# Starting the first L1 query projection on TensorE inside the tail of the sparse-FFN stage, with the tail's weight and context splits reordered

A Trainium2 kernel in raw Bass, reviewed for correctness before it was run.

## The reference

~~~python
import numpy as np
import jax
import jax.numpy as jnp
def _softmax(x, axis=-1):
    return jax.nn.softmax(x, axis=axis)
def _gelu(x):
    return jax.nn.gelu(x, approximate=True)
def _silu(x):
    return jax.nn.silu(x)
def _sigmoid(x):
    return jax.nn.sigmoid(x)
def _layernorm(x, axis=-1, eps=1e-05):
    m = jnp.mean(x, axis=axis, keepdims=True)
    v = jnp.var(x, axis=axis, keepdims=True)
    return (x - m) / jnp.sqrt(v + eps)
def _scatter_add(tgt, idx, src, axis=0):
    return tgt.at[idx].add(src)
def _segment_sum(src, seg, n):
    return jax.ops.segment_sum(src, seg, n)
kernel_name = 'mk_xattn_ffn_d2_seqx_r8_8b9961'
def setup_inputs(seed: int=0):
    np.random.seed(seed)
    _w = jnp.asarray
    def _rec_inputs():
        import jax
        import jax.numpy as jnp
        _rk = jax.random.key(seed)
        x = -0.0003929 + 0.9999 * jax.random.normal(jax.random.fold_in(_rk, 1), (32, 64, 512), jnp.float32)
        _lenS = 64 - jax.random.randint(jax.random.fold_in(_rk, 7), (32,), 0, max(1, 64 // 4) + 1, jnp.int32)
        _lenS2 = 64 - jax.random.randint(jax.random.fold_in(_rk, 8), (32,), 0, max(1, 64 // 4) + 1, jnp.int32)
        _ctx_4096P = jax.random.normal(jax.random.fold_in(_rk, 11), (32, 16, 512), jnp.float32)
        _ctx_4096c = jax.random.dirichlet(jax.random.fold_in(_rk, 511), 0.3 * jnp.ones((16,), jnp.float32), (32, 64))
        _ctx_4096t = jnp.einsum('bsk,bkd->bsd', _ctx_4096c, _ctx_4096P)
        _ctx_4096t = _ctx_4096t * jax.lax.rsqrt(jnp.mean(jnp.square(_ctx_4096t)) + 1e-12) * 0.953939
        ctx_4096 = -5.78663e-05 + 0.999831 * (_ctx_4096t + 0.3 * jax.random.normal(jax.random.fold_in(_rk, 611), (32, 64, 512), jnp.float32))
        _validS = jnp.arange(64)[None, :] < _lenS[:, None]
        _validS2 = jnp.arange(64)[None, :] < _lenS2[:, None]
        _causal = jnp.tril(jnp.ones((64, 64), dtype=bool))
        mask_1x1xSxS2_ff0 = jnp.where(jnp.ones((1, 1, 64, 64), dtype=bool), 0.0, -1000000000.0).astype(jnp.float32)
        return (x, ctx_4096, mask_1x1xSxS2_ff0)
    x, ctx_4096, mask_1x1xSxS2_ff0 = _rec_inputs()
    def _L0_xattn_setup():
        import jax, jax.numpy as jnp
        import numpy as np
        EPS = 1e-06
        def rmsnorm(x, w):
            xf = x.astype(jnp.float32)
            var = jnp.mean(xf * xf, axis=-1, keepdims=True)
            return (xf * jax.lax.rsqrt(var + EPS)).astype(x.dtype) * w
        key = jax.random.key(seed)
        ks = jax.random.split(key, 6)
        B, T, S, Dt, Df = (4, 128, 72, 512, 512)
        text = jax.random.normal(ks[0], (B, T, Dt), dtype=jnp.float32)
        features = jax.random.normal(ks[1], (B, S, Df), dtype=jnp.float32)
        lim_q = float(np.sqrt(6.0 / (Dt + Df)))
        lim_k = float(np.sqrt(6.0 / (Df + Df)))
        Wq_w = jax.random.uniform(ks[2], (Df, Dt), minval=-lim_q, maxval=lim_q, dtype=jnp.float32)
        Wk_w = jax.random.uniform(ks[3], (Df, Df), minval=-lim_k, maxval=lim_k, dtype=jnp.float32)
        bq = 1.0 / np.sqrt(Dt)
        bk = 1.0 / np.sqrt(Df)
        Wq_b = jax.random.uniform(ks[4], (Df,), minval=-bq, maxval=bq, dtype=jnp.float32)
        Wk_b = jax.random.uniform(ks[5], (Df,), minval=-bk, maxval=bk, dtype=jnp.float32)
        fn_w = jnp.ones((Df,), dtype=jnp.float32)
        qn_w = jnp.ones((Df,), dtype=jnp.float32)
        kn_w = jnp.ones((Df,), dtype=jnp.float32)
        return {'text': text, 'features': features, 'Wq_w': Wq_w, 'Wq_b': Wq_b, 'Wk_w': Wk_w, 'Wk_b': Wk_b, 'fn_w': fn_w, 'qn_w': qn_w, 'kn_w': kn_w}
    _L0_xattn_all = _L0_xattn_setup()
    _L0_xattn_in = {k: v for k, v in _L0_xattn_all.items() if k in ('Wq_w', 'Wq_b', 'Wk_w', 'Wk_b', 'fn_w', 'qn_w', 'kn_w')}
    del _L0_xattn_all
    def _L0_ffn_setup():
        import jax, jax.numpy as jnp
        import numpy as np
        DIM = 512
        INTER = 1792
        SPARSITY = 32
        RANK = 16
        key = jax.random.key(seed)
        ks = jax.random.split(key, 5)
        B, T = (32, 1)
        x = jax.random.normal(ks[0], (B, T, DIM), dtype=jnp.float32)
        c1_w = jax.random.normal(ks[1], (RANK, DIM), dtype=jnp.float32) * (1.0 / np.sqrt(DIM))
        c2_w = jax.random.normal(ks[2], (INTER, RANK), dtype=jnp.float32) * (1.0 / np.sqrt(RANK))
        w1 = jax.random.normal(ks[3], (INTER, DIM), dtype=jnp.float32) * (1.0 / np.sqrt(DIM))
        w2t = jax.random.normal(ks[4], (INTER, DIM), dtype=jnp.float32) * (1.0 / np.sqrt(INTER))
        return {'x': x, 'c1_w': c1_w, 'c2_w': c2_w, 'w1': w1, 'w2t': w2t}
    _L0_ffn_all = _L0_ffn_setup()
    _L0_ffn_in = {k: v for k, v in _L0_ffn_all.items() if k in ('c1_w', 'c2_w', 'w1', 'w2t')}
    del _L0_ffn_all
    def _L1_xattn_setup():
        import jax, jax.numpy as jnp
        import numpy as np
        B, Q, K, D = (1, 128, 6404, 512)
        H, KVH, HD = (32, 8, 128)
        GROUPS = H // KVH
        EPS = 1e-05
        def _rmsnorm(x, w):
            xf = x.astype(jnp.float32)
            var = jnp.mean(xf * xf, axis=-1, keepdims=True)
            return (xf * jax.lax.rsqrt(var + EPS)).astype(x.dtype) * w
        key = jax.random.key(seed)
        ks = jax.random.split(key, 8)
        s = 0.02
        return {'hidden_states': jax.random.normal(ks[0], (B, Q, D), jnp.float32), 'cross_attention_states': jax.random.normal(ks[1], (B, K, D), jnp.float32), 'attention_mask': jnp.zeros((B, 1, Q, K), jnp.float32), 'Wq': jax.random.normal(ks[2], (H * HD, D), jnp.float32) * s, 'Wk': jax.random.normal(ks[3], (KVH * HD, D), jnp.float32) * s, 'Wv': jax.random.normal(ks[4], (KVH * HD, D), jnp.float32) * s, 'Wo': jax.random.normal(ks[5], (D, H * HD), jnp.float32) * s, 'q_norm_w': jnp.ones((HD,), jnp.float32), 'k_norm_w': jnp.ones((HD,), jnp.float32)}
    _L1_xattn_all = _L1_xattn_setup()
    _L1_xattn_in = {k: v for k, v in _L1_xattn_all.items() if k in ('Wq', 'Wk', 'Wv', 'Wo', 'q_norm_w', 'k_norm_w')}
    del _L1_xattn_all
    def _L1_ffn_setup():
        import jax, jax.numpy as jnp
        import numpy as np
        IN_F = 512
        OUT_F = 512
        N_CLUSTERS = 64
        THRESHOLD = 0.01
        TEMPERATURE = 0.1
        BATCH, SEQ = (4, 256)
        key = jax.random.key(seed)
        k1, k2, k3, k4, k5 = jax.random.split(key, 5)
        s = 1.0 / np.sqrt(IN_F)
        return {'input': jax.random.normal(k1, (BATCH, SEQ, IN_F), dtype=jnp.float32), 'weight': jax.random.normal(k2, (OUT_F, IN_F), dtype=jnp.float32) * s, 'bias': jax.random.uniform(k3, (OUT_F,), dtype=jnp.float32, minval=-s, maxval=s), 'centroids': jax.random.normal(k4, (N_CLUSTERS, IN_F), dtype=jnp.float32) * s, 'assignments': jax.random.randint(k5, (OUT_F,), 0, N_CLUSTERS, dtype=jnp.int32)}
    _L1_ffn_all = _L1_ffn_setup()
    _L1_ffn_in = {k: v for k, v in _L1_ffn_all.items() if k in ('weight', 'bias', 'centroids', 'assignments')}
    del _L1_ffn_all
    return {'x': x, 'ctx_4096': ctx_4096, 'mask_1x1xSxS2_ff0': mask_1x1xSxS2_ff0, 'L0_xattn_Wq_w': _L0_xattn_in['Wq_w'], 'L0_xattn_Wq_b': _L0_xattn_in['Wq_b'], 'L0_xattn_Wk_w': _L0_xattn_in['Wk_w'], 'L0_xattn_Wk_b': _L0_xattn_in['Wk_b'], 'L0_xattn_fn_w': _L0_xattn_in['fn_w'], 'L0_xattn_qn_w': _L0_xattn_in['qn_w'], 'L0_xattn_kn_w': _L0_xattn_in['kn_w'], 'L0_ffn_c1_w': _L0_ffn_in['c1_w'], 'L0_ffn_c2_w': _L0_ffn_in['c2_w'], 'L0_ffn_w1': _L0_ffn_in['w1'], 'L0_ffn_w2t': _L0_ffn_in['w2t'], 'L1_xattn_Wq': _L1_xattn_in['Wq'], 'L1_xattn_Wk': _L1_xattn_in['Wk'], 'L1_xattn_Wv': _L1_xattn_in['Wv'], 'L1_xattn_Wo': _L1_xattn_in['Wo'], 'L1_xattn_q_norm_w': _L1_xattn_in['q_norm_w'], 'L1_xattn_k_norm_w': _L1_xattn_in['k_norm_w'], 'L1_ffn_weight': _L1_ffn_in['weight'], 'L1_ffn_bias': _L1_ffn_in['bias'], 'L1_ffn_centroids': _L1_ffn_in['centroids'], 'L1_ffn_assignments': _L1_ffn_in['assignments']}
def reference(x, ctx_4096, mask_1x1xSxS2_ff0, L0_xattn_Wq_w, L0_xattn_Wq_b, L0_xattn_Wk_w, L0_xattn_Wk_b, L0_xattn_fn_w, L0_xattn_qn_w, L0_xattn_kn_w, L0_ffn_c1_w, L0_ffn_c2_w, L0_ffn_w1, L0_ffn_w2t, L1_xattn_Wq, L1_xattn_Wk, L1_xattn_Wv, L1_xattn_Wo, L1_xattn_q_norm_w, L1_xattn_k_norm_w, L1_ffn_weight, L1_ffn_bias, L1_ffn_centroids, L1_ffn_assignments):
    import jax
    import jax.numpy as jnp
    def _L0_xattn_ref(text, features, Wq_w, Wq_b, Wk_w, Wk_b, fn_w, qn_w, kn_w):
        import jax, jax.numpy as jnp
        import numpy as np
        EPS = 1e-06
        def rmsnorm(x, w):
            xf = x.astype(jnp.float32)
            var = jnp.mean(xf * xf, axis=-1, keepdims=True)
            return (xf * jax.lax.rsqrt(var + EPS)).astype(x.dtype) * w
        features_n = rmsnorm(features, fn_w)
        Q = jnp.einsum('btd,fd->btf', text, Wq_w) + Wq_b
        K = jnp.einsum('bsd,fd->bsf', features_n, Wk_w) + Wk_b
        Q = rmsnorm(Q, qn_w)
        K = rmsnorm(K, kn_w)
        scale = 1.0 / jnp.sqrt(jnp.asarray(K.shape[-1], dtype=Q.dtype))
        scores = jnp.einsum('btf,bsf->bts', Q, K) * scale
        attn = jax.nn.softmax(scores, axis=-1)
        attended = jnp.einsum('bts,bsf->btf', attn, features_n)
        return attended
    def _L0_ffn_ref(x, c1_w, c2_w, w1, w2t):
        import jax, jax.numpy as jnp
        import numpy as np
        DIM = 512
        INTER = 1792
        SPARSITY = 32
        RANK = 16
        B, T, M = x.shape
        xf = x.reshape(B * T, M)
        inter = xf @ c1_w.T @ c2_w.T
        n_blocks = INTER // SPARSITY
        blk = inter.reshape(B * T, n_blocks, SPARSITY)
        idx = jnp.argmax(blk, axis=-1) + jnp.arange(0, INTER, SPARSITY)
        w1_g = w1[idx]
        w2_g = w2t[idx]
        h = jax.nn.relu(jnp.einsum('bkm,bm->bk', w1_g, xf))
        out = jnp.einsum('bk,bkm->bm', h, w2_g)
        return out.reshape(B, T, M)
    def _L1_xattn_ref(hidden_states, cross_attention_states, attention_mask, Wq, Wk, Wv, Wo, q_norm_w, k_norm_w):
        import jax, jax.numpy as jnp
        import numpy as np
        B, Q, K, D = (1, 128, 6404, 512)
        H, KVH, HD = (32, 8, 128)
        GROUPS = H // KVH
        EPS = 1e-05
        def _rmsnorm(x, w):
            xf = x.astype(jnp.float32)
            var = jnp.mean(xf * xf, axis=-1, keepdims=True)
            return (xf * jax.lax.rsqrt(var + EPS)).astype(x.dtype) * w
        bsz, q_len, _ = hidden_states.shape
        kv_len = cross_attention_states.shape[1]
        q = (hidden_states @ Wq.T).reshape(bsz, q_len, H, HD).transpose(0, 2, 1, 3)
        k = (cross_attention_states @ Wk.T).reshape(bsz, kv_len, KVH, HD).transpose(0, 2, 1, 3)
        v = (cross_attention_states @ Wv.T).reshape(bsz, kv_len, KVH, HD).transpose(0, 2, 1, 3)
        q = _rmsnorm(q, q_norm_w)
        k = jnp.repeat(k, GROUPS, axis=1)
        v = jnp.repeat(v, GROUPS, axis=1)
        k = _rmsnorm(k, k_norm_w)
        scale = 1.0 / np.sqrt(HD)
        scores = jnp.einsum('bhqd,bhkd->bhqk', q, k) * scale
        scores = scores + attention_mask[:, :, :, :kv_len]
        probs = jax.nn.softmax(scores.astype(jnp.float32), axis=-1).astype(q.dtype)
        out = jnp.einsum('bhqk,bhkd->bhqd', probs, v)
        out = out.transpose(0, 2, 1, 3).reshape(bsz, q_len, H * HD)
        return out @ Wo.T
    def _L1_ffn_ref(input, weight, bias, centroids, assignments):
        import jax, jax.numpy as jnp
        import numpy as np
        IN_F = 512
        OUT_F = 512
        N_CLUSTERS = 64
        THRESHOLD = 0.01
        TEMPERATURE = 0.1
        BATCH, SEQ = (4, 256)
        shape = input.shape
        x = input.reshape(-1, shape[-1])
        dots = jax.nn.softmax(x @ centroids.T / TEMPERATURE, axis=-1)
        hits = dots > THRESHOLD
        query_sel = jnp.any(hits, axis=1)
        cluster_sel = jnp.any(hits, axis=0)
        row_sel = cluster_sel[assignments]
        dense = x @ weight.T + bias
        out = jnp.where(query_sel[:, None] & row_sel[None, :], dense, jnp.zeros((), dense.dtype))
        return out.reshape(*shape[:-1], -1)
    x = x + _L0_xattn_ref(_layernorm(x, axis=-1), ctx_4096, L0_xattn_Wq_w, L0_xattn_Wq_b, L0_xattn_Wk_w, L0_xattn_Wk_b, L0_xattn_fn_w, L0_xattn_qn_w, L0_xattn_kn_w)
    x = x + _L0_ffn_ref(_layernorm(x, axis=-1), L0_ffn_c1_w, L0_ffn_c2_w, L0_ffn_w1, L0_ffn_w2t)
    x = x + _L1_xattn_ref(_layernorm(x, axis=-1), ctx_4096, mask_1x1xSxS2_ff0, L1_xattn_Wq, L1_xattn_Wk, L1_xattn_Wv, L1_xattn_Wo, L1_xattn_q_norm_w, L1_xattn_k_norm_w)
    x = x + _L1_ffn_ref(_layernorm(x, axis=-1), L1_ffn_weight, L1_ffn_bias, L1_ffn_centroids, L1_ffn_assignments)
    return x
_drawn_inputs = setup_inputs
def setup_inputs(seed=0):
    import zlib
    import numpy as np
    out = dict(_drawn_inputs(seed))
    spreads = {'L0_xattn_fn_w': (1.0, 0.2),
     'L0_xattn_qn_w': (1.0, 0.2),
     'L0_xattn_kn_w': (1.0, 0.2),
     'L1_xattn_q_norm_w': (1.0, 0.6),
     'L1_xattn_k_norm_w': (1.0, 0.6)}
    factors = {'L0_xattn_Wq_b': 5.482, 'L0_xattn_Wk_b': 8.0, 'L1_ffn_bias': 3.62}
    for name, (base, spread) in spreads.items():
        noise = np.random.default_rng([zlib.crc32(name.encode()), seed]).standard_normal(out[name].shape)
        drawn = base * np.exp(spread * noise) if base else spread * noise
        out[name] = jnp.asarray(drawn.astype(out[name].dtype))
    for name, factor in factors.items():
        out[name] = (out[name] * factor).astype(out[name].dtype)
    return out
~~~

## The kernel before

This version passed the check below.

Parts that the change does not touch are left out, as marked.

~~~python
from contextlib import ExitStack
import numpy as np
import concourse.bass as bass
from concourse import mybir
F32 = mybir.dt.float32
F32R = mybir.dt.float32r
BF16 = mybir.dt.bfloat16
F16 = mybir.dt.float16
I32 = mybir.dt.int32
ALU = mybir.AluOpType
ACT = mybir.ActivationFunctionType
AX = mybir.AxisListType
P = 128
D = 512
KD = D // P
ROWS = 2048
S = 64
CHUNK = 512
TPC = CHUNK // P
NCH = ROWS // CHUNK
NT = ROWS // P
INTER = 1792
NI = INTER // P
QC = 448
NQ = INTER // QC
SPARSE = 32
BPQ = QC // SPARSE
RANK = 16
RK3 = 3 * 32
H = 32
KVH = 8
HD = 128
G = H // KVH
NCL = 64
LN_EPS = 1e-5
L0_EPS = 1e-6
L1_EPS = 1e-5
OFF = -3e38
MEAN = D ** -0.5
SHARED = KD * G * HD + KD * 2 * HD + G * D + KD * CHUNK
W1P = KD * INTER // 4
EXP_BITS = 0x7f800000
TINY = 2.0 ** -24
TOP = 2.0 ** 14
ACT_UP = 2.0 ** 10
FFN_UP = 2.0 ** 2
W1_TOP = 2.0 ** 3
SUM_DOWN = 2.0 ** -19
LOW_DOWN = 2.0 ** -16
KV_DOWN = 2.0 ** -24
PROB_UP = 2.0 ** 14
OUT_DOWN = 2.0 ** -14
KEY_UP = 2.0 ** 11
KEY_EPS = (KV_DOWN * KEY_UP) ** -2
# ... lines 55 to 58 left out
class Prep:
    def __init__(self, nc, ctx, mem):
        self.m = mem
        sem = lambda n: ctx.enter_context(nc.semaphore(n))
# ... lines 63 to 121 left out
def persistent(nc, ctx):
    m = Mem()
    sb = lambda n, s, d=F32: ctx.enter_context(nc.sbuf_tensor(n, s, d))
# ... lines 125 to 135 left out
    m.l1_q_in, m.l1_kv_in, m.l1_o_in = (ctx.enter_context(nc.semaphore(n)) for n in ("l1_wq_in", "l1_wkv_in", "l1_wo_in"))
    m.l1_c_in = [ctx.enter_context(nc.semaphore(f"l1_ctx{n}_in")) for n in range(2)]
    m.l1_const_in, m.s_wm = (ctx.enter_context(nc.semaphore(n)) for n in ("l1_const_in", "l1_wmax_steps"))
    m.l1_wqk = sb("l1_wqk", [P, HD])
    m.wtop, m.wpow, m.winv, m.wscale = sb("wtop", [P, 9]), sb("wpow", [P, 9]), sb("winv", [P, 9]), sb("wscale", [P, 9])
    m.s_wmT, m.s_ws = (ctx.enter_context(nc.semaphore(n)) for n in ("l1_wmax_ps", "l1_wscale_steps"))
    m.wqh_ok, m.wql_ok, m.wkvh_ok, m.wkvl_ok, m.s_cTh, m.s_cTl = (
        ctx.enter_context(nc.semaphore(n)) for n in ("l1_wq_hi_ok", "l1_wq_ok", "l1_wkv_hi_ok", "l1_wkv_ok", "l1_cT_hi_ok",
# ... lines 144 to 152 left out
    m.bank = [ctx.enter_context(nc.psum_tensor(f"bank{i}", [P, 512], F32)) for i in range(8)]
    return m
def l0_attention(nc, ctx, big_ctx, m, prep, fw, a):
    l0 = Mem()
    sb = lambda n, s, d=F32: ctx.enter_context(nc.sbuf_tensor("a0_" + n, s, d))
    a0_sems = []
    def sem(n):
        a0_sems.append(nc.alloc_semaphore("a0_" + n))
# ... lines 161 to 163 left out
    RING, F_RING = 4, 3
# ... lines 165 to 191 left out
    NP, PW = 7, NI * D // 7
# ... lines 193 to 195 left out
    big = big_ctx.enter_context(nc.sbuf_tensor("a0_big", [P, 4 * KD * D + 2 * KD * CHUNK + 2 * F_RING * D], F32R))
# ... lines 197 to 228 left out
    MAX_AT = {n: n - 1 for n in range(1, 5)}
    MAX2_AT = {n: n - 6 for n in range(6, 13)}
    SPLIT_AT = {n: n - 7 for n in range(7, 15)}
    C_AT = 6
    STAT_AT = {5 + t: t for t in range(TPC)}
    ROOT_AT = 9
    NORM_AT = {NT - 6 + t: t for t in range(TPC)}
    PREP_AT = {NT - 5 + t: t for t in range(TPC)}
    s_n0 = sem("first_rows_norm")
    LOAD_AT = {2: 2, 3: 3, 4: 0, 5: 1, 10: 2, 12: 3}
# ... lines 239 to 423 left out
    def act_steps(act, before_exps):
# ... lines 425 to 511 left out
        def body(n, first=False, ahead=True, project=True):
# ... lines 513 to 552 left out
            if n == C_AT:
                act.wait_ge(s_wmx, 13)
                act.activation(c1_raw, c1_raw, ACT.Copy, scale=w1_scale[:, 1:2]).then_inc(s_w1s, 1)
                act.wait_ge(s_w1s, 1)
                act.copy(fw.c1_hi[:, :, :], fw.c1_raw[:, :, :]).then_inc(ch_ok, 1)
# ... lines 558 to 561 left out
        for k in range(KD):
            act.wait_ge(wk_in[k // 2], 16)
            act.activation(w_hi[1][:, k, :], w_raw[1][:, k, :], ACT.Copy, scale=fnw_T[:, k:k + 1]).then_inc(wh_ok, 1)
        def split_wq(ks):
            act.wait_ge(wq_in[ks[0] // 2], 16)
# ... lines 567 to 583 left out
    def dve_steps(dve, before_last):
# ... lines 585 to 593 left out
        def rows_T(n):
            dve.wait_ge(s_xTh, n + 1)
            dve.tensor_tensor(xT_lo[:, :, :], blk(bxT), xT_hi[:, :, :], ALU.subtract).then_inc(s_xTl, 1)
        def key_bias(n):
            dve.wait_ge(s_k, n + 1)
            wait_features_root(dve, n)
            dve.scalar_tensor_tensor(kb[:, :], bk_bank[:, :], crs(n), bk, ALU.mult, ALU.add).then_inc(s_kb, 1)
        def query_bias(n):
            dve.wait_ge(s_q, n + 1)
            dve.tensor_tensor(qb[:, :], bq_bank[:, :], bq, ALU.add).then_inc(s_qb, 1)
        def scale_keys(n):
# ... lines 605 to 629 left out
        def first_body():
# ... lines 631 to 641 left out
            statistics(4)
        def body(n, first=False, ahead=True, project=True):
            if first:
                first_body()
# ... lines 646 to 767 left out
    def pe_steps(pe, filler):
        def rows_T(n):
            pe.wait_ge(s_xn, n + 1)
            for k in range(KD):
                ins = pe.transpose(bxT[:, k * P:(k + 1) * P], xn[:, k * P:(k + 1) * P], m.ident[:, :])
            ins.then_inc(s_xT, 1)
        def project_k(n, first=False, ks=range(KD)):
            if 0 in ks:
                pe.wait_ge(s_cTl, n + 1)
            for k in ks:
                if first:
# ... lines 779 to 781 left out
            if KD - 1 in ks:
                ins.then_inc(s_k, 1)
        def project_q(n, first=False):
            pe.wait_ge(s_xTl, n + 1)
            for k in range(KD):
                if first:
                    pe.wait_ge(wl_ok, KD + k + 1)
                ins = split_mm(pe, bq_bank[:, :], xT_hi[:, k, :], xT_lo[:, k, :], w_hi[0][:, k, :], w_lo[0][:, k, :],
                               k == 0, k == KD - 1)
            ins.then_inc(s_q, 1)
        def q_T(n):
            pe.wait_ge(s_qb, n + 1)
# ... lines 794 to 801 left out
        def attend(n):
# ... lines 803 to 805 left out
            row = bass.ts(n % F_RING, D)
            split_mm(pe, b_att[:, :], pT_hi[:, :], pT_lo[:, :], f_hi[:, row], f_lo[:, row], True, True).then_inc(s_att, 1)
        def body(n, first=False, ahead=True, project=True):
            if project and not first:
                project_k(n + 1)
# ... lines 811 to 884 left out
def weight_scales(dve, m, n, cols):
# ... lines 886 to 892 left out
    dve.wait_ge(m.s_ws, n * 5 + 4)
    dve.reciprocal(m.wscale[:, 0:cols], m.winv[:, 0:cols]).then_inc(m.s_ws, 1)
def largest_q(dve, m, r, n):
    dve.wait_ge(m.l1_q_in, 16 * (n + 1))
# ... lines 897 to 906 left out
def stage_l0_attention_sparse_ffn(nc, m, prep, fw, r, a):
    with ExitStack() as ctx:
        sb = lambda n, s, d=F32: ctx.enter_context(nc.sbuf_tensor("f0_" + n, s, d))
        sem = lambda n: ctx.enter_context(nc.semaphore("f0_" + n))
# ... lines 911 to 919 left out
        NH = NI // 2
        NP, EARLY = 7, 2
        PW = NI * D // NP
# ... lines 923 to 958 left out
        def _(sp):
# ... lines 960 to 972 left out
            def hidden_T(n, e):
                if n:
                    sp.wait_ge(s_og, 2 * (n - 1) + e + 1)
                sp.wait_ge(s_hh, n * NQ + 2 * e + 2)
                sp.dma_start_transpose(hT_hi[:, e * NH:(e + 1) * NH, :], h_hi[:, half_cols(e)]).then_inc(s_hT[e], 16)
                sp.wait_ge(s_hl, n * NQ + 2 * e + 2)
                sp.dma_start_transpose(hT_lo[:, e * NH:(e + 1) * NH, :], h_lo[:, half_cols(e)]).then_inc(s_hT[e], 16)
            def rows_T(k, t):
                at, rows = k * TPC + t, slice(t * P, (t + 1) * P)
                to_hi, to_lo = (m.xT1_hi, m.xT1_lo) if k == 3 else (m.xT_hi, m.xT_lo)
                if at:
                    sp.wait_ge(s_xT, 32 * at)
                if k != 3:
                    sp.wait_ge(s_h, (min(k, 3) * TPC + t + 1) * NQ)
                sp.wait_ge(s_xrh, at + 1)
                sp.dma_start_transpose(to_hi[:, :, rows], xr_hi[:, t, :]).then_inc(s_xT, 16)
                sp.wait_ge(s_xrl, at + 1)
                sp.dma_start_transpose(to_lo[:, :, rows], xr_lo[:, t, :]).then_inc(s_xT, 16)
            for n in range(NT):
                k, tiles = lo_at.get(n, (None, ()))
# ... lines 993 to 1022 left out
        def _(pool):
# ... lines 1024 to 1028 left out
            def rank_marks(n, q):
                pool.wait_ge(s_eq, n * NQ + q + 1)
                pool.tensor_tensor(rank[q % 2][:, :].rearrange("p (b s) -> p b s", s=SPARSE),
                                   eq[q % 2][:, :].rearrange("p (b s) -> p b s", s=SPARSE),
# ... lines 1033 to 1037 left out
            def hidden_lo(n, q):
                if n:
                    pool.wait_ge(s_hT[q // 2], 32 * n)
                pool.wait_ge(s_hh, n * NQ + q + 1)
                pool.tensor_tensor(h_lo[:, quarter(q)], h[:, quarter(q)], h_hi[:, quarter(q)], ALU.subtract).then_inc(s_hl, 1)
            def rows_lo(k, t):
                if k:
                    pool.wait_ge(s_xT, 32 * k * TPC)
                pool.wait_ge(s_xrh, k * TPC + t + 1)
                pool.tensor_tensor(xr_lo[:, t, :], m.xln[:, t, :], xr_hi[:, t, :], ALU.subtract).then_inc(s_xrl, 1)
# ... lines 1048 to 1076 left out
        def _(act):
            def split_w2(n):
                if n < EARLY:
                    act.wait_ge(l0.s_w2m, l0.w2_maxima + 7)
                    act.wait_ge(l0.s_q, NT)
                    act.wait_ge(l0.w2_in[n], 16 * (5 - n))
                elif n < EARLY + 3:
                    act.wait_ge(raw_in[min(n - EARLY, 1)], 16 if n == EARLY else 32)
                else:
                    act.wait_ge(l0.w2_in[n - 5], 16 * (11 - n))
                act.activation(raw[n], raw[n], ACT.Copy, scale=l0.w2_scale[:, 0:1]).then_inc(s_w2s, 1)
                act.wait_ge(s_w2s, n + 1)
                act.copy(w2_hi[:, n * PW:(n + 1) * PW], raw[n]).then_inc(wh_ok, 1)
            l0.act(act, lambda: split_w2(0))
            def low_hi(n):
                act.wait_ge(s_low, low_turn(n))
                act.activation(low[:, bass.ts(n % TPC, P)], low_bank[0:RK3, 0:P], ACT.Copy, scale=LOW_DOWN).then_inc(s_lowh, 1)
            def hidden_hi(n, q):
                if n:
                    act.wait_ge(s_hT[q // 2], 32 * n)
                act.wait_ge(s_hm, n * NQ + q + 1)
                act.copy(h_hi[:, quarter(q)], h[:, quarter(q)]).then_inc(s_hh, 1)
            def rows_norm(k):
# ... lines 1100 to 1103 left out
            def rows_hi(k):
                if k:
                    act.wait_ge(s_xT, 32 * k * TPC)
                act.wait_ge(prep.norm, passes[k][0] + 1)
                for t in range(TPC):
                    act.copy(xr_hi[:, t, :], m.xln[:, t, :]).then_inc(s_xrh, 1)
            act.wait_ge(s_low, 1)
            act.activation(low[:, :], first_low[0:RK3, :], ACT.Copy, scale=LOW_DOWN).then_inc(s_lowh, 1)
            split_w2(1)
            split_w2(2)
            for n in range(NT):
                c, t = n // TPC, n % TPC
                if n in norm_at:
                    rows_norm(norm_at[n])
                if n == 0:
                    split_w2(3)
                hidden_hi(n, 0)
                hidden_hi(n, 1)
                if TPC <= n + 1 < NT:
                    low_hi(n + 1)
                if n in norm_at:
                    rows_hi(norm_at[n])
                if n == 0:
                    split_w2(4)
                hidden_hi(n, 2)
                hidden_hi(n, 3)
                if n == 0:
                    split_w2(5)
                    split_w2(6)
            act.wait_ge(s_h, NT * NQ)
            act.wait_ge(m.s_ws, 5)
            for h_ in range(2):
                cols = slice(h_ * HD, (h_ + 1) * HD)
                ins = act.activation(m.wkv_hi[:, :, cols], r.kv[:, :, cols], ACT.Copy, scale=m.wscale[:, 1 + h_:2 + h_])
            ins.then_inc(m.wkvh_ok, 1)
            act.activation(m.cT0_hi, r.c, ACT.Copy, scale=m.wscale[:, 4:5]).then_inc(m.s_cTh, 1)
            for k in range(KD):
                act.activation(m.wq_hi[:, k, :], r.q[:, k, :], ACT.Copy, scale=m.wscale[:, 0:1]).then_inc(m.wqh_ok, 1)
        @block.vector
        def _(dve):
            blocks = lambda ap: ap.rearrange("p (b s) -> p b s", s=SPARSE)
            def find_max(n, q):
                e = n * NQ + q + 1
                inter = blocks(i_banks[q % 2][:, 0:QC])
                dve.wait_ge(s_i, e)
                dve.tensor_reduce(bmax[q % 2][:, :], inter, AX.X, ALU.max).then_inc(s_max, 1)
                dve.wait_ge(s_max, e)
                dve.tensor_tensor(blocks(eq[q % 2][:, :]), inter,
                                  bmax[q % 2][:, :].unsqueeze(2).broadcast_to([P, BPQ, SPARSE]),
                                  ALU.is_equal).then_inc(s_eq, 1)
            def select(n, q):
                e = n * NQ + q + 1
                rk = blocks(rank[q % 2][:, :])
                dve.wait_ge(s_rank, e)
                dve.tensor_reduce(rmax[q % 2][:, :], rk, AX.X, ALU.max).then_inc(s_hot, 1)
                dve.wait_ge(s_hot, 2 * e - 1)
                dve.tensor_tensor(rk, rk, rmax[q % 2][:, :].unsqueeze(2).broadcast_to([P, BPQ, SPARSE]),
                                  ALU.is_equal).then_inc(s_hot, 1)
                dve.wait_ge(s_hot, 2 * e)
                dve.wait_ge(s_h, e)
                if n:
                    dve.wait_ge(s_hl, e - NQ)
                dve.scalar_tensor_tensor(h[:, quarter(q)], h_bank(e - 1)[:, 0:QC], 0.0, rank[q % 2][:, :],
                                         ALU.max, ALU.mult).then_inc(s_hm, 1)
            def add_out(n):
                dve.wait_ge(s_og, 2 * (n + 1))
                xt = m.x[:, bass.ts(n, D)]
                dve.scalar_tensor_tensor(xt, o_banks[n % 2][:, :], fw.w_out[:, :], xt, ALU.mult, ALU.add).then_inc(s_x, 1)
            def low_lo(n, cols, from_bank):
                dve.wait_ge(s_lowh, low_turn(n))
                dve.scalar_tensor_tensor(low[32:64, cols], from_bank, LOW_DOWN, low[32:64, cols], ALU.mult,
                                         ALU.subtract).then_inc(s_lowl, 1)
# ... lines 1176 to 1220 left out
            dve.wait_ge(l0.s_x, NT)
            dve.wait_ge(l0.cl_ok, 3)
            find_max(0, 0)
            find_max(0, 1)
            for n in range(NT):
                c, t = n // TPC, n % TPC
                select(n, 0)
                select(n, 1)
                if TPC <= n + 1 < NT:
                    low_lo(n + 1, bass.ts((n + 1) % TPC, P), low_bank[32:64, 0:P])
                if n in stats_at:
                    k, tiles = stats_at[n]
                    p, cn, up = passes[k]
                    prep.dve_stats(dve, p, cn, tiles, up)
                next_weights(c, t, 0)
                if 2 <= n < NT - 1:
                    add_out(n - 1)
                find_max(n, 2)
                find_max(n, 3)
                if n == 1:
                    add_out(0)
                next_weights(c, t, 1)
                select(n, 2)
                select(n, 3)
                if n + 1 < NT:
                    find_max(n + 1, 0)
                    find_max(n + 1, 1)
            dve.wait_ge(m.wkvh_ok, 1)
            for h_ in range(2):
                cols = slice(h_ * HD, (h_ + 1) * HD)
                ins = dve.scalar_tensor_tensor(m.wkv_lo[:, :, cols], r.kv[:, :, cols], m.wscale[:, 1 + h_:2 + h_],
                                               m.wkv_hi[:, :, cols], ALU.mult, ALU.subtract)
            ins.then_inc(m.wkvl_ok, 1)
            dve.wait_ge(m.s_cTh, 1)
            dve.scalar_tensor_tensor(m.cT0_lo, r.c, m.wscale[:, 4:5], m.cT0_hi, ALU.mult, ALU.subtract).then_inc(m.s_cTl, 1)
            add_out(NT - 2)
            for k in range(KD):
                dve.wait_ge(m.wqh_ok, k + 1)
                ins = dve.scalar_tensor_tensor(m.wq_lo[:, k, :], r.q[:, k, :], m.wscale[:, 0:1], m.wq_hi[:, k, :], ALU.mult,
                                               ALU.subtract)
            ins.then_inc(m.wql_ok, 1)
            add_out(NT - 1)
        @block.tensor
        def _(pe):
            def block_scores(n, q):
                if q == 0:
                    pe.wait_ge(s_lowl, low_turn(n))
                if n or q >= 2:
                    pe.wait_ge(s_eq, n * NQ + q - 1)
                pe.matmul(i_banks[q % 2][:, 0:QC], low[:, bass.ts(n % TPC, P)], c2st[:, quarter(q)], start=True,
                          stop=True).then_inc(s_i, 1)
            def hidden(n, q):
                e, rows = n * NQ + q, bass.ts(n % TPC, P)
                if n >= TPC and q == 0:
                    pe.wait_ge(s_xT, 32 * (n - TPC + 1))
                if e >= 3 and e != 5:
                    pe.wait_ge(s_hm, e - 3 if 6 <= e <= 8 else e - 2)
                elif e == 1:
                    pe.wait_ge(s_lowl, 1)
                for k in range(KD):
                    ins = split_mm(pe, h_bank(e)[:, 0:QC], m.xT_hi[:, k, rows], m.xT_lo[:, k, rows],
                                   w1_hi[:, k, quarter(q)], w1_lo[:, k, quarter(q)], k == 0, k == KD - 1)
                ins.then_inc(s_h, 1)
            def low_rank(n):
                rows = bass.ts(n % TPC, P)
                pe.wait_ge(s_xT, 32 * (n - TPC + 1))
                if n > TPC:
                    pe.wait_ge(s_lowl, low_turn(n) - 1)
                for k in range(KD):
                    ins = split_mm(pe, low_bank[0:RK3, 0:P], c1_hi[:, k, :], c1_lo[:, k, :], m.xT_hi[:, k, rows],
                                   m.xT_lo[:, k, rows], k == 0, k == KD - 1)
                ins.then_inc(s_low, 1)
            def out_half(n, e):
                pe.wait_ge(s_hT[e], 32 * (n + 1))
                if n >= 2 and e == 0:
# ... lines 1296 to 1354 left out
            first_out_half(1)
            hidden(2, 0)
            block_scores(2, 0)
            block_scores(2, 1)
            out_half(1, 0)
            for n in range(2, NT - 1):
                if n > 2:
                    hidden(n, 0)
                hidden(n, 1)
                if n == NT - 2:
                    weight_max_T(0)
                if n + 1 >= TPC:
                    low_rank(n + 1)
                out_half(n - 1, 1)
                block_scores(n, 2)
                block_scores(n, 3)
                if n == NT - 2:
                    weight_max_T(1)
                hidden(n, 2)
                hidden(n, 3)
                block_scores(n + 1, 0)
                block_scores(n + 1, 1)
                if n == NT - 2:
                    pe.wait_ge(m.s_ws, 1)
                out_half(n, 0)
            n = NT - 1
            hidden(n, 0)
            hidden(n, 1)
            block_scores(n, 2)
            block_scores(n, 3)
            hidden(n, 2)
            hidden(n, 3)
            out_half(n - 1, 1)
            out_half(n, 0)
            out_half(n, 1)
            pe.wait_ge(s_xT, 32 * len(passes) * TPC)
        return l0.sems
def stage_l1_attention_gated_ffn(nc, m, prep, r, a, done_sems):
    p0 = NCH
    with ExitStack() as ctx:
        sb = lambda n, s, d=F32: ctx.enter_context(nc.sbuf_tensor("a1_" + n, s, d))
        sem = lambda n: ctx.enter_context(nc.semaphore("a1_" + n))
        bank = m.bank
        NB = TPC * 2
        q_raw, kv_raw, o_raw = r.q, r.kv, r.o
        craw = [r.c, m.craw1]
        wq_hi, wq_lo, wkv_hi, wkv_lo = m.wq_hi, m.wq_lo, m.wkv_hi, m.wkv_lo
        second_wo = r.c.rearrange("p k f -> p (k f)").bitcast(F16).rearrange("p (w k f) -> p w k f", w=2, k=G)
        wo_hi, wo_lo = [m.wo_hi, second_wo[:, 0, :, :]], [m.wo_lo, second_wo[:, 1, :, :]]
        xT_hi = [m.xT_hi, m.xT1_hi] + [sb(f"xT_hi{c}", [P, KD, CHUNK], F16) for c in range(2, NCH)]
        xT_lo = [m.xT_lo, m.xT1_lo] + [sb(f"xT_lo{c}", [P, KD, CHUNK], F16) for c in range(2, NCH)]
        xr_hi, xr_lo = sb("xr_hi", [P, TPC, D], F16), sb("xr_lo", [P, TPC, D], F16)
        cT_hi = [m.cT0_hi] + [sb(f"cT_hi{c}", [P, KD, CHUNK], F16) for c in range(1, NCH)]
        cT_lo = [m.cT0_lo] + [sb(f"cT_lo{c}", [P, KD, CHUNK], F16) for c in range(1, NCH)]
        qr_hi, qr_lo = sb("qr_hi", [P, TPC, G * HD], F16), sb("qr_lo", [P, TPC, G * HD], F16)
        qT_hi, qT_lo = sb("qT_hi", [P, 2, TPC * G, S], F16), sb("qT_lo", [P, 2, TPC * G, S], F16)
        qss = sb("qss", [P, 2, TPC, 2])
        v_hi, v_lo = ([sb(f"v_{w}{e}", [P, TPC, HD], F16) for e in range(2)] for w in ("hi", "lo"))
        kn = sb("kn", [P, TPC, HD])
        kT_hi, kT_lo = sb("kT_hi", [P, TPC * P], F16), sb("kT_lo", [P, TPC * P], F16)
        kn_hi, kn_lo = sb("kn_hi", [P, TPC * P], F16), sb("kn_lo", [P, TPC * P], F16)
        p_hi, p_lo = ([sb(f"p_{w}{u}", [P, NB * S], F16) for u in range(2)] for w in ("hi", "lo"))
        prob = [sb(f"prob{u}", [P, NB * S]) for u in range(2)]
        pT_hi = [sb(f"pT_hi{u}", [P, NB * S], F16) for u in range(2)]
        pT_lo = [sb(f"pT_lo{u}", [P, NB * S], F16) for u in range(2)]
        oT_hi, oT_lo = sb("oT_hi", [P, TPC * G, P], F16), sb("oT_lo", [P, TPC * G, P], F16)
        squares = oT_lo[:, :, :].bitcast(BF16)
        squares_beside = kn_hi[:, :].bitcast(BF16).rearrange("p (h f) -> p h f", h=G)
        mask = sb("mask", [P, S])
# ... lines 1424 to 1464 left out
        gsb = lambda n, s, d=F32: ctx.enter_context(nc.sbuf_tensor("f1_" + n, s, d))
        gsem = lambda n: ctx.enter_context(nc.semaphore("f1_" + n))
# ... lines 1467 to 1522 left out
        def _(sp):
# ... lines 1524 to 1552 left out
            def load_q(n):
                sp.wait_ge(wql_ok, n)
                sp.dma_start(q_raw[:, :, :], a.l1_wq[n]).then_inc(q_in, 16)
            def load_kv(n):
# ... lines 1557 to 1561 left out
            def load_ctx(c):
                sp.wait_ge(s_cTl, c - 1)
                sp.dma_start(craw[c % 2][:, :, :], a.ctxT[c]).then_inc(c_in[c % 2], 16)
            def rows_T(k, tiles=range(TPC)):
                c = rows_of[k]
                for t in tiles:
                    rows = slice(t * P, (t + 1) * P)
                    sp.wait_ge(s_rh, k * TPC + t + 1)
                    sp.dma_start_transpose(xT_hi[c][:, :, rows], xr_hi[:, t, :]).then_inc(s_rT, 16)
                    sp.wait_ge(s_rl, k * TPC + t + 1)
                    sp.dma_start_transpose(xT_lo[c][:, :, rows], xr_lo[:, t, :]).then_inc(s_rT, 16)
            load_ctx(2)
            sp.wait_ge(prep.shift, p0 + 3)
# ... lines 1575 to 1580 left out
            for g in range(KVH):
                for c in range(NCH):
# ... lines 1583 to 1615 left out
                    if (g, c) == (0, 3):
                        sp.wait_ge(s_cTl, 4)
                        sp.dma_start(gw_raw[:, :, :], a.l1_w).then_inc(gw_in, 16)
                    if (g, c) == (0, 1):
# ... lines 1620 to 1636 left out
        def _(pool):
# ... lines 1638 to 1655 left out
            def rows_lo(k, tiles=range(TPC)):
                if k:
                    pool.wait_ge(s_rT, rows_ready(k - 1))
                for t in tiles:
                    pool.wait_ge(s_rh, k * TPC + t + 1)
                    pool.tensor_tensor(xr_lo[:, t, :], m.xln[:, t, :], xr_hi[:, t, :], ALU.subtract).then_inc(s_rl, 1)
            def body(c, g, fresh=False, ahead=True):
                i = g * NCH + c
                add_mask(i, 0)
# ... lines 1665 to 1726 left out
        def _(act):
            def split_q(n):
                act.wait_ge(s_ws, n * 5 + 5)
                act.activation(wq_hi[:, :, :], q_raw, ACT.Copy, scale=wscale[:, 0:1]).then_inc(wqh_ok, 1)
            def split_kv(n):
                act.wait_ge(s_kv, n * NCH * 2)
# ... lines 1733 to 1736 left out
            def split_o(n):
                act.wait_ge(s_x, (n - 1 if holds(n * NCH - 1) else n) * NCH * TPC + 1)
                act.activation(wo_hi[n % 2][:, :, :], o_raw, ACT.Copy, scale=wscale[:, 3:4]).then_inc(woh_ok, 1)
            def split_ctx(c):
                if c > 1:
                    act.wait_ge(c_in[c % 2], 48)
                act.activation(cT_hi[c][:, :, :], craw[c % 2][:, :, :], ACT.Copy, scale=ctx_scale(c)).then_inc(s_cTh, 1)
            def query(n, t):
                act.wait_ge(s_q, n * TPC + t + 1)
                if n and t == 0:
                    act.wait_ge(s_qT, queries_turned(n - 1) if n > 1 else first_turned)
                    act.wait_ge(s_qve, n + 1 if n > 1 else 1)
                if n == 1 and t == 2:
                    act.wait_ge(s_qve, 2)
                    act.wait_ge(s_qT, queries_turned(0))
                act.activation(qr_hi[:, t, :], q_banks[t][:, :], ACT.Copy, scale=SUM_DOWN).then_inc(s_qact, 1)
                for h in range(G):
                    scratch = squares_beside[:, h, :] if t == TPC - 1 and holds(n - 2) else squares[:, t * G + h, :]
# ... lines 1755 to 1785 left out
            def split_gated():
                act.wait_ge(s_gm, 7)
                act.activation(cent_hi, cent_raw, ACT.Copy, scale=gscale[:, 1:2]).then_inc(gwh_ok, 1)
                act.activation(gw_hi, gw_raw[:, :, :], ACT.Copy, scale=gscale[:, 0:1]).then_inc(gwh_ok, 1)
            def outputs(i, u, halves=range(2)):
                act.wait_ge(s_pv, i * 2 + u + 1)
# ... lines 1792 to 1803 left out
            def rows_hi(k, p, tiles=range(TPC)):
# ... lines 1805 to 1807 left out
                for t in tiles:
                    if k == 1:
                        act.wait_ge(s_rT, tile_ready(0, max(t, 2)))
                    act.copy(xr_hi[:, t, :], m.xln[:, t, :]).then_inc(s_rh, 1)
            def body(c, g, fresh=False, ahead=True):
                i = g * NCH + c
                if c == 0 and not fresh:
# ... lines 1815 to 1856 left out
            def bias_rows(n):
                act.wait_ge(s_hit, (n // TPC + 1) * 4 - 1)
                if n not in bias_first and n >= TPC:
                    act.wait_ge(s_b, bias_at[spare_of[n]])
                act.activation(chosen_bias(n), bias, ACT.Copy, scale=row_sel[:, n:n + 1]).then_inc(s_y, 1)
            def last_step():
                exps(last, 0)
# ... lines 1864 to 1897 left out
        def _(dve):
# ... lines 1899 to 1910 left out
            def query_eps(n):
                dve.wait_ge(s_ws, n * 5 + 5)
                dve.tensor_tensor(wsq[:, :], wscale[:, 0:4], wscale[:, 0:4], ALU.mult).then_inc(s_gain, 1)
            def query_eps2(n):
                dve.wait_ge(s_gain, n * 3 + 1)
# ... lines 1916 to 1926 left out
            def split_ctx(c):
                dve.wait_ge(s_cTh, c + 1)
                dve.scalar_tensor_tensor(cT_lo[c][:, :, :], craw[c % 2][:, :, :], ctx_scale(c), cT_hi[c][:, :, :],
                                         ALU.mult, ALU.subtract).then_inc(s_cTl, 1)
            def split_q(n):
                dve.wait_ge(wqh_ok, n + KD)
                dve.scalar_tensor_tensor(wq_lo[:, :, :], q_raw, wscale[:, 0:1], wq_hi[:, :, :], ALU.mult,
                                         ALU.subtract).then_inc(wql_ok, 1)
            def split_kv(n):
                dve.wait_ge(wkvh_ok, n + 1)
# ... lines 1937 to 1941 left out
            def split_o(n):
                dve.wait_ge(woh_ok, n + 1)
                dve.scalar_tensor_tensor(wo_lo[n % 2][:, :, :], o_raw, wscale[:, 3:4], wo_hi[n % 2][:, :, :], ALU.mult,
                                         ALU.subtract).then_inc(wol_ok, 1)
            def add_out(c, i, t, banks=o_banks):
                dve.wait_ge(s_o, i * TPC + t + 1)
                xt = m.x[:, bass.ts(c * TPC + t, D)]
# ... lines 1949 to 2095 left out
            def chosen_half(h, cols):
                dve.wait_ge(s_t, NT + h)
                dve.copy_predicated(m.x[:, bass.ts(NT - 1, D)][:, cols], col_bank[:, cols].bitcast(I32),
                                    z[NT - 1][:, cols]).then_inc(s_out, 1)
            def body(c, g, fresh=False, ahead=True):
                i = g * NCH + c
                first_step = fresh and c == 0
# ... lines 2103 to 2337 left out
        def _(pe):
            def weight_max_T(n):
                for w in range(4):
                    ins = pe.transpose(wmax_bank[:, w * P:(w + 1) * P], wtop2_b[:, w, :], ident16[:, :])
                ins.then_inc(s_wmT, 1)
            def query(c, n, t, weights=None, fresh=None, first=False):
                query_waits(n, t, weights, fresh, first)
                query_part(c, t, range(KD)).then_inc(s_q, 1)
            def query_part(c, t, parts):
                rows = slice(t * P, (t + 1) * P)
                for k in parts:
                    ins = split_mm(pe, q_banks[t][:, :], xT_hi[c][:, k, rows], xT_lo[c][:, k, rows],
                                   wq_hi[:, k, :], wq_lo[:, k, :], k == 0, k == KD - 1)
                return ins
            def query_waits(n, t, weights=None, fresh=None, first=False):
                if t == 0 and weights is not None:
                    pe.wait_ge(wql_ok, weights + 1)
                if t == 2 and not first:
                    pe.wait_ge(s_x, (n - 1) * TPC + (0 if holds(n - 2) else 1))
# ... lines 2357 to 2438 left out
            def dense(n):
                dense_part(n, range(KD)).then_inc(s_d, 1)
            def body(c, g, fresh=False, ahead=True):
                i = g * NCH + c
                cn = (c + 1) % NCH
# ... lines 2444 to 2450 left out
                if first_step:
                    query(1, 1, 1)
                    query_waits(1, 2)
                    query_part(1, 2, range(0, 2))
                scores(i, 1)
                if first_step:
                    query_part(1, 2, range(2, KD)).then_inc(s_q, 1)
                if not ahead and c == 1:
                    pe.wait_ge(s_gm, 2)
# ... lines 2460 to 2469 left out
                if fresh:
                    pe.wait_ge(s_cTl, c + 2)
                held = holds(i - 1)
                keys_values(cn, i + 1, range(0, TPC if held else 3), kv_weights)
# ... lines 2474 to 2515 left out
                pe.wait_ge(s_x, last * TPC + 4)
                dense(6)
                pe.wait_ge(s_x, last * TPC + 5)
                dense(7)
                logits(2)
                pe.wait_ge(s_ge, 2)
                prep.pe_transpose(pe, pf + 3, fourth_T)
                pe.wait_ge(s_t, 6)
                dense(8)
                logits(3)
                pe.wait_ge(s_t, 7)
                dense(9)
                pe.wait_ge(s_t, 8)
                dense_part(10, range(0, 3))
                pe.wait_ge(s_hit, NCH * 4 - 2)
                pe.wait_ge(const_ok, 3)
                pe.wait_ge(s_ge, 3)
                for n in range(NT):
                    ins = pe.matmul(cnt_bank[0:NCL, 0:1], hits[:, n, :], ones_bf[:, :], start=n == 0, stop=n == NT - 1)
                ins.then_inc(s_cnt, 1)
                dense_part(10, range(3, KD)).then_inc(s_d, 1)
                dense_part(11, range(0, 1))
                pe.wait_ge(s_cl, 1)
                pe.wait_ge(member_ok, 2)
                pe.matmul(col_bank[:, :], cl_sel[:, :], member, start=True, stop=True).then_inc(s_col, 1)
                dense_part(11, range(1, KD)).then_inc(s_d, 1)
                dense(12)
                for n in range(13, NT - 1):
                    pe.wait_ge(s_t, n - 4)
                    dense(n)
                pe.wait_ge(s_t, NT - 5)
                for cols, into in zip(half_columns, half_banks):
                    dense_part(NT - 1, range(KD), cols, into).then_inc(s_d, 1)
            query(0, 0, 0, 0, first=True)
            query(0, 0, 1, 0, first=True)
            pe.wait_ge(s_cTl, 1)
            keys_values(0, 0, range(TPC), 0, first_kv)
            query(0, 0, 2, 0, first=True)
            query(0, 0, 3, 0, first=True)
            run(pe, body)
            last_step()
def network(nc, a):
    with ExitStack() as ctx:
        m = persistent(nc, ctx)
        prep = Prep(nc, ctx, m)
        r = Mem()
        cut = [0, KD * G * HD, KD * (G + 2) * HD, KD * (G + 2) * HD + G * D, SHARED]
        r.q, r.kv, r.o, r.c = (m.shared[:, lo:hi].rearrange("p (k f) -> p k f", k=KD) for lo, hi in zip(cut, cut[1:]))
        with ExitStack() as early:
            fw = Mem()
            sb = lambda n, s, d=F32R: early.enter_context(nc.sbuf_tensor(n, s, d))
            fw.w1_hi, fw.w1_lo = m.w16[:, 0:KD * INTER], m.w16[:, KD * INTER:2 * KD * INTER]
            fw.w_out = sb("w_out", [P, 1], F32)
            fw.c1_raw, fw.c2_raw = sb("c1_raw", [P, KD, RK3], F32), sb("h", [P, INTER], F32)
            fw.c1_hi, fw.c1_lo = sb("c1_hi", [P, KD, RK3], F16), sb("c1_lo", [P, KD, RK3], F16)
            fw.c2st = sb("c2st", [RK3, INTER])
            a0_sems = stage_l0_attention_sparse_ffn(nc, m, prep, fw, r, a)
        stage_l1_attention_gated_ffn(nc, m, prep, r, a, a0_sems)
def kernel(**inputs):
    import concourse.bacc as bacc
    from concourse.bass_utils import run_bass_kernel_spmd
    given = {n: np.asarray(v) for n, v in inputs.items()}
    def blocks(w, *lead):
        return w.reshape(*lead, -1, P, w.shape[-1]).swapaxes(-3, -2)
    ctx_rows = given["ctx_4096"].reshape(ROWS, D)
    wk = given["L1_xattn_Wk"].T.reshape(D, KVH, HD)
    wv = given["L1_xattn_Wv"].T.reshape(D, KVH, HD)
# ... lines 2583 to 2612 left out
    for name, v in laid.items():
        v = np.ascontiguousarray(v)
        arrays[f"in_{name}"] = v
        a.__dict__[name] = nc.dram_tensor(f"in_{name}", v.shape, mybir.dt.from_np(v.dtype), kind="ExternalInput").ap()
    a.out = nc.dram_tensor("out_x", (ROWS, D), F32, kind="ExternalOutput").ap()
# ... lines 2618 to 2621 left out
~~~

## The change

TensorE has idle time at the end of the sparse-FFN stage while it waits for the last hidden tile to be transposed. The change fills that time with the first L1 query tile: `wq_hi` products for k = 0 and 1 before `out_half(NT-1, 0)`, then the `wq_lo` products and all of k = 2 after `out_half(NT-1, 1)`. The open sum stays in `bank[2]`, and the L1 stage adds only k = 3. ScalarE and VectorE split `wq` before the first context chunk so that the operands arrive in time.

~~~diff
--- before.py
+++ after.py
@@ -1135,11 +1135,11 @@
             for h_ in range(2):
                 cols = slice(h_ * HD, (h_ + 1) * HD)
                 ins = act.activation(m.wkv_hi[:, :, cols], r.kv[:, :, cols], ACT.Copy, scale=m.wscale[:, 1 + h_:2 + h_])
             ins.then_inc(m.wkvh_ok, 1)
-            act.activation(m.cT0_hi, r.c, ACT.Copy, scale=m.wscale[:, 4:5]).then_inc(m.s_cTh, 1)
             for k in range(KD):
                 act.activation(m.wq_hi[:, k, :], r.q[:, k, :], ACT.Copy, scale=m.wscale[:, 0:1]).then_inc(m.wqh_ok, 1)
+            act.activation(m.cT0_hi, r.c, ACT.Copy, scale=m.wscale[:, 4:5]).then_inc(m.s_cTh, 1)
         @block.vector
         def _(dve):
             blocks = lambda ap: ap.rearrange("p (b s) -> p b s", s=SPARSE)
             def find_max(n, q):
@@ -1250,16 +1250,16 @@
                 cols = slice(h_ * HD, (h_ + 1) * HD)
                 ins = dve.scalar_tensor_tensor(m.wkv_lo[:, :, cols], r.kv[:, :, cols], m.wscale[:, 1 + h_:2 + h_],
                                                m.wkv_hi[:, :, cols], ALU.mult, ALU.subtract)
             ins.then_inc(m.wkvl_ok, 1)
-            dve.wait_ge(m.s_cTh, 1)
-            dve.scalar_tensor_tensor(m.cT0_lo, r.c, m.wscale[:, 4:5], m.cT0_hi, ALU.mult, ALU.subtract).then_inc(m.s_cTl, 1)
-            add_out(NT - 2)
             for k in range(KD):
                 dve.wait_ge(m.wqh_ok, k + 1)
                 ins = dve.scalar_tensor_tensor(m.wq_lo[:, k, :], r.q[:, k, :], m.wscale[:, 0:1], m.wq_hi[:, k, :], ALU.mult,
                                                ALU.subtract)
             ins.then_inc(m.wql_ok, 1)
+            add_out(NT - 2)
+            dve.wait_ge(m.s_cTh, 1)
+            dve.scalar_tensor_tensor(m.cT0_lo, r.c, m.wscale[:, 4:5], m.cT0_hi, ALU.mult, ALU.subtract).then_inc(m.s_cTl, 1)
             add_out(NT - 1)
         @block.tensor
         def _(pe):
             def block_scores(n, q):
@@ -1384,10 +1384,22 @@
             block_scores(n, 3)
             hidden(n, 2)
             hidden(n, 3)
             out_half(n - 1, 1)
+            l1_rows, l1_query = slice(0, P), bank[2]
+            pe.wait_ge(s_hm, NT * NQ - 2)
+            pe.wait_ge(s_xT, 32 * (4 * TPC + 1))
+            pe.wait_ge(m.wqh_ok, 2)
+            for k in range(2):
+                pe.matmul(l1_query[:, :], m.xT_hi[:, k, l1_rows], m.wq_hi[:, k, :], start=k == 0, stop=False)
+                pe.matmul(l1_query[:, :], m.xT_lo[:, k, l1_rows], m.wq_hi[:, k, :], start=False, stop=False)
             out_half(n, 0)
             out_half(n, 1)
+            pe.wait_ge(m.wql_ok, 1)
+            for k in range(2):
+                pe.matmul(l1_query[:, :], m.xT_hi[:, k, l1_rows], m.wq_lo[:, k, :], start=False, stop=False)
+            split_mm(pe, l1_query[:, :], m.xT_hi[:, 2, l1_rows], m.xT_lo[:, 2, l1_rows], m.wq_hi[:, 2, :], m.wq_lo[:, 2, :],
+                     False, False)
             pe.wait_ge(s_xT, 32 * len(passes) * TPC)
         return l0.sems
 def stage_l1_attention_gated_ffn(nc, m, prep, r, a, done_sems):
     p0 = NCH
@@ -2545,9 +2557,10 @@
                     dense(n)
                 pe.wait_ge(s_t, NT - 5)
                 for cols, into in zip(half_columns, half_banks):
                     dense_part(NT - 1, range(KD), cols, into).then_inc(s_d, 1)
-            query(0, 0, 0, 0, first=True)
+            query_waits(0, 0, 0, first=True)
+            query_part(0, 0, range(3, KD)).then_inc(s_q, 1)
             query(0, 0, 1, 0, first=True)
             pe.wait_ge(s_cTl, 1)
             keys_values(0, 0, range(TPC), 0, first_kv)
             query(0, 0, 2, 0, first=True)
~~~

## The check

The check is the build for the chip, then a run in the instruction-level simulator with its race detector on. The run must end, and the outputs must be finite and agree with the reference within bounds. The ways it can end:

A. it passes
B. a data race: two accesses to the same memory (SBUF, PSUM or DRAM) that nothing orders, a PSUM bank conflict among them
C. a semaphore race: a wait that different increments can meet, or an increment or clear that is not ordered with a wait and can change what the wait sees
D. deadlock or hang: instructions wait on each other for ever, whether the build finds the cycle, the simulator stops, or the run times out
E. NaN or inf turns up in an output or on the way
F. wrong values: finite, but they differ from the reference by more than the check allows
G. a read of memory that was never written or still holds another tile's data, or an access out of bounds
H. the build refuses the kernel: no space, an operand or instruction that the hardware rules do not allow, or a check of the builder such as low-precision accumulation
I. the chip stops the program with an error

## The review, before the run

**PSUM bank handed over (least trust).** `l1_query` is `bank[2]`, which must be free in stage 0 and must be `q_banks[0]` in L1. Both definitions are in left-out lines.
- The waits in `hidden` allow a reconstruction. `e-2` in steady state means three rotating banks. No wait at e = 5 means one fresh bank there. `e-3` for 6..8 means the rotation slips by one.
- That gives `h_bank(e)` = rotation `(e-1) % 3` after e = 5. So e = 61 takes slot 0, e = 62 slot 1, and e = 60 and 63 slot 2.
- `pe.wait_ge(s_hm, NT * NQ - 2)` waits for 62. `select(15, 1)` has `e` = 62 and reads `h_bank(61)`, so slot 0 is free exactly then. `bank[2]` as slot 0 fits this wait.
- `select(15, 2)` and `select(15, 3)` read the other two banks, so there is no bank conflict with them.
- A different `q_banks[0]` would break the sum. The shown lines support the match but do not prove it.

**Accumulation.** Only k = 0 of the first matmul has `start=True`.
- The Trainium skill's PSUM page says such a matmul clears written-bits only in its own bank and quadrants. The `out_half` groups in between use `o_banks`, so they leave the open sum alone.
- Terms for k = 0 and 1: hi·hi and lo·hi early, hi·lo later. k = 2 is a full `split_mm`. k = 3 comes from `query_part(0, 0, range(3, KD))`, where `k == 0` is false and stop is true. Each product appears once.
- `s_q` is raised by the final k = 3 matmul, so readers see the whole sum.

**xT operand.** `rows_T` numbers tiles `k * TPC + t`. Pass 4 writes `m.xT`, and pass 3 writes `m.xT1`.
- Tile 16 is pass 4, t = 0, rows 0..127, the same as `l1_rows`.
- `pe.wait_ge(s_xT, 32 * (4 * TPC + 1))` is 544. Tile 17 is issued only after SP itself sees 544, so no later DMA can fill the count. Later tiles write other columns.

**Weight operands.** `wqh_ok >= 2` covers `wq_hi` for k = 0 and 1, in ScalarE order. `wql_ok >= 1` comes after VectorE's k = 3 subtraction. VectorE has by then waited for `wqh_ok` 4, so `wq_hi[2]` and every `wq_lo` are ordered.

**Deadlock.** The new TensorE waits, all but the one for `wql_ok`, stand before `out_half(15, 0)`.
- ScalarE's tail needs `s_h` 64, raised by `hidden(15, 3)` earlier, and `s_ws` 5, produced in the VectorE loop.
- `wq_lo` now precedes `add_out(14)`, so `wql_ok` needs no further output half. `add_out(14)` needs `s_og` 30, raised by `out_half(14, 1)`, which stands before the new waits.
- `hidden_T(15, 0)` and `hidden_T(15, 1)` need `s_og` 29 and 30, both already raised. SP can therefore reach `rows_T(4, 0)` even if that call follows them.
- `rows_T(4, 0)` needs `s_h` 52. No shown dependency leads back to `out_half(15, *)`.

**Moved context split.** ScalarE raises `s_cTh` after `wq_hi`; VectorE waits for it and raises `s_cTl` after `cT0_lo`.
- `load_ctx(2)` waits for `s_cTl` 1 before overwriting `r.c`. The key projection waits for `s_cTl` 1 before reading `cT0`. Counts and order are unchanged.
- `load_q` still waits for `wql_ok` before overwriting `q_raw`.

**Cross-stage reuse.** `wq_hi`, `wq_lo`, `xT` and the banks are persistent. L1's first visible TensorE call is still the query, with its `wql_ok` wait, and it writes the same bank as before.

**Shapes and numerics.** Operands are [128, 128] by [128, 512] fp16 into one fp32 bank. Only the summation order changes.

Chances: A 86, B 4, C 1, D 3, E 1, F 3, G 1, H 1, I 0.
Forecast: A

## The result

The version passed the check. It also gave the right result on a Trainium2 chip.

## Which parts matter

Each of these was run through the same check:

- the change without its part at lines 1139 to 1142 (from `act.activation(m.cT0_hi, r.c, ACT.Copy, scale=m.wscale[:, 4:5]).then_i`) of the kernel before: passed the check
- the change without its part at lines 1254 to 1256 (from `dve.wait_ge(m.s_cTh, 1)`) of the kernel before: failed with a data race ("RaceCondition: Single-core race (core 0) / READ(x_res) without proper synchronization with prior op WRITE(x_res) which is DVE instruction #695, but this READ is only synchronized with DVE instructions through #691. / Prior Instruction I-3849 : DVE TensorScalarPtr wait:S[f0_out_half]>=30 out=[dt.float32@x_res_set+7168:[[8192, 128], [1, 512]]] in=[dt.float32@bank6_set:[[512, 128], [1, 512]], dt.float32@w_out_set:[[1, 128], [1, 1]], dt.float32@x_res_set+7168:[[8192, 128], [1, 512]]] op0=AluOpType.mult reverse0=False op1=AluOpType.add reverse1=False apply_tr")

## Why

The change holds because each operand of the early matmuls is covered by a wait, and the moved splits keep their counts.

**The PSUM bank.** The stage-0 side must be finished with `bank[2]` before the `start=k == 0` matmul.
- From the waits in `hidden`, index e reuses the bank of e-3 once e is 9 or more. Indices 61, 62 and 63 therefore lie in three different banks.
- `pe.wait_ge(s_hm, NT * NQ - 2)` waits for 62. That count is raised by `select(15, 1)`, which reads `h_bank(61)`. The wait for `wqh_ok` 2 asks for more: ScalarE raises it after `hidden_hi(15, 3)`, which waits for `s_hm` 64. By then all three hidden banks have been read, so the explicit 62 adds no ordering that `wqh_ok` 2 does not already give.
- `h_bank` and `q_banks` are defined in left-out lines. Correct values in the simulator and on the chip require the bank that holds the partial sum to be `q_banks[0]`. They do not show which hidden index used it last.

**The open sum across the stage boundary.** `out_half(15, 0)` and `out_half(15, 1)` run while the sum is open. The Trainium skill, "PSUM — Partial Sum Buffer", limits a start's clearing to its own bank and quadrants, so groups in other banks leave the sum alone.
- The tool message shows `add_out` of tile 14 reading `bank6_set`. `o_banks[0]` is therefore bank 6. `o_banks[1]`, used by `out_half(15, *)`, is not shown.
- In L1, `query_part(0, 0, range(3, KD))` computes `k == 0` as false, so nothing restarts the group. Keeping `range(KD)` would issue another `start=True` at k = 0 while the sum is still open (not run).

**The transposed rows.** `pe.wait_ge(s_xT, 32 * (4 * TPC + 1))` is 544, the end of tile 16. SP issues tile 17 only after `sp.wait_ge(s_xT, 32 * at)` with at = 17, also 544, so no later transfer can complete the count. Without the `+ 1`, that wait by itself would not cover tile 16 (not run; SP's loop order is left out).

**The weights.** `wqh_ok` 2 covers `wq_hi` for k = 0 and 1. `wql_ok` 1 follows the last `wq_lo`, before which VectorE waited for `wqh_ok` 4. That also orders `wq_hi[:, 2, :]`.

**No cycle.** `out_half(14, 1)` stands before the new TensorE waits and raises `s_og` to 30. VectorE's `add_out(14)` and SP's `hidden_T(15, *)` ask for no more than that.

**The reordered splits.** The run that kept ScalarE's old order passed, so moving `cT0_hi` is not needed for correctness.

The other run needs care. Lines 1254 to 1256 are only the removed lines; the same three are added again after `wql_ok`. Left out this way, `add_out(14)` appears twice. The racing write is at `x_res_set+7168`, and 7168 is 14 × 512, so it is tile 14. The likely reader is the second copy: VectorE's waits between the copies are on `wqh_ok`, the second copy's own wait is on `s_og`, and none covers the first copy's completion. The reader's engine is not named, so this is an inference.

On that reading, the run shows that the detector wants a wait between two in-place adds to one tile. It does not show that the old VectorE order, with single copies, would fail (not run). By the code it would not deadlock, since `s_og` 30 does not depend on the new waits.

Whether the overlap saves time is not shown.

## On a chip

A simulator pass leaves open the chip's real timing and its PSUM behaviour: the PSUM page cited above says a bank collision between engines raises an error and a wrongly cleared accumulation group gives wrong numbers without one. Here a right result on a Trainium2 chip is reported. Nothing shown says how many chip runs were made or whether the kernel became faster.

## The review in hindsight

The forecast was right. Its bank count from the waits in `hidden` was sound (62 frees index 61, while 62 and 63 use the other two banks), but it missed that `wqh_ok` 2 already implies `s_hm` 64 through `hidden_hi(15, 3)`, which frees all three. Two further counts were right: 544 as the exact end of tile 16, and `s_og` 30 raised before the new waits.

Two steps were thinner than they read. "The `out_half` groups in between use `o_banks`, so they leave the open sum alone" takes for granted that no `o_banks` entry is `bank[2]`; the definition is left out, and the later tool message confirms only `o_banks[0]`.

The review also followed the moved `add_out(NT - 2)` only as a deadlock question. It did not check `m.x`, which `add_out` updates in place. The closing lines were in view: `add_out(14)` and `add_out(15)` use separate column ranges through `bass.ts(n, D)`, and each appears once in the tail. The failing part run shows what happens when that count is two.

"Counts and order are unchanged" is true for the semaphore chain but loose for VectorE's program order, which did change.

## What to carry to other kernels

When a PSUM sum is left open across a stage boundary, check four things: the last reader of the bank, that nothing else writes that bank in between, that the continuation does not restart the group, and that each product appears once. When an in-place update is moved, check that it remains exactly once. Order a second VectorE read-modify-write of the same tile with a wait or an explicit drain, even though both are on the same engine: the Trainium skill, "VectorE: DVE Perf Modes", reports stale reads between consecutive Vector instructions with no semaphore between them. Before reading a part-left-out run as proof that an order matters, see whether it restored the old order or duplicated an instruction.
